# A change to a kernel

A Trainium2 kernel in raw Bass. Each change is traced through the code before it is run; then its result is given, and at the end why.

## The inputs

From the reference program:

~~~python
kernel_name = 'mk_prb_d2_jaxref_r8_49e8df'
~~~

The reference program's inputs, by name, type and shape:

~~~text
L0_attn_x: float32 [16, 256, 128]
L0_attn_Wqkv: float32 [384, 128]
L0_attn_Wout: float32 [128, 128]
L0_ffn_wg: float32 [128, 8]
L0_ffn_W: float32 [8, 128, 128]
L0_ffn_b: float32 [8, 128]
L1_attn_Wqkv: float32 [384, 128]
L1_attn_bqkv: float32 [384]
L1_attn_Wout: float32 [128, 128]
L1_attn_bout: float32 [128]
L1_attn_Wgate: float32 [128, 128]
L1_attn_bgate: float32 [128]
L1_attn_pos_bias: float32 [38, 16]
L1_ffn_gate_w: float32 [128, 8]
L1_ffn_gate_b: float32 [8]
L1_ffn_w1: float32 [8, 128, 512]
L1_ffn_b1: float32 [8, 512]
L1_ffn_w2: float32 [8, 512, 128]
L1_ffn_b2: float32 [8, 128]
L1_ffn_ws1: float32 [128, 512]
L1_ffn_bs1: float32 [512]
L1_ffn_ws2: float32 [512, 128]
L1_ffn_bs2: float32 [128]
~~~

## The kernel

This version passes the check below. Parts that the changes do not touch are left out, as marked.

~~~python
from contextlib import ExitStack
import concourse.bass as bass
from concourse import mybir
F32 = mybir.dt.float32
BF16 = mybir.dt.bfloat16
I32 = mybir.dt.int32
ALU = mybir.AluOpType
ACT = mybir.ActivationFunctionType
AX = mybir.AxisListType
P = 128
B, T, D = 16, 256, 128
H, DK = 16, 8
NT = B * T // P
ST = 4
NS = NT // ST
SC = ST * P
E = 8
# ... lines 18 to 31 left out
LINE = 640
# ... lines 33 to 43 stand in the diff
            return ctx.enter_context(nc.sbuf_tensor(name, shape, dt))
# ... lines 45 to 51 stand in the diff
        flip = sb("flip", [P, P])
# ... lines 53 to 56 left out
        bcol = sb("bcol", [P, E * HC + HC + 3])
# ... lines 58 to 62 left out
        bdiag1 = sb("bdiag1", [4 * E + 1, ST, D])
        upper = sb("upper", [P, P])
        ones_sq = sb("ones_sq", [P, P])
        rank8 = sb("rank8", [P, E])
# ... lines 67 to 78 stand in the diff
        comb_s = sb("comb_s", [P, ST, E])
        combT = sb("combT", [4 * E + 1, P])
        acc = [sb(f"acc{i}", [P, ST, D]) for i in range(2)]
# ... lines 82 to 87 stand in the diff
        brow = egraw[0:E * HC + HC + 3, 0:P]
        eg = [sb(f"eg{u}", [P, T]) for u in range(2)]
# ... lines 90 to 103 left out
        xn = sb("xn", [P, ST, D])
        xnT = sb("xnT", [P, SC])
# ... lines 106 to 114 left out
        wide = [sb(f"wide{q}", [P, 4 * LW]) for q in range(4)]
# ... lines 116 to 118 left out
        psS = [ctx.enter_context(nc.psum_tensor(f"psS{i}", [P, 2, 512], F32)) for i in range(2)]
        psN = [ctx.enter_context(nc.psum_tensor(f"psN{i}", [P, 512], F32)) for i in range(2)]
        psA = ctx.enter_context(nc.psum_tensor("psA", [P, 512], F32))
        psB = ctx.enter_context(nc.psum_tensor("psB", [P, 512], F32))
# ... lines 123 to 125 left out
        newt, xn_done, xn_turned, xnT_done, xnT_kept = sem("newt"), sem("xn_done"), sem("xn_turned"), sem("xnT_done"), sem("xnT_kept")
        q_ps, k_ps, v_ps = sem("q_ps"), sem("k_ps"), sem("v_ps")
        hi_done, rest_done, mid_done, lo_done = sem("hi_done"), sem("rest_done"), sem("mid_done"), sem("lo_done")
        v_out, logits_out, vpad_done = sem("v_out"), sem("logits_out"), sem("vpad_done")
# ... lines 130 to 133 left out
        stored = sem("stored")
        masks_done, ones_done = sem("masks_done"), sem("ones_done")
        late_in, later_in, wt1_ps, wt1_done = sem("late_in"), sem("later_in"), sem("wt1_ps"), sem("wt1_done")
        lines_done, lines_in, tables_in = sem("lines_done"), sem("lines_in"), sem("tables_in")
        pos_in, key_ps, key_done = sem("pos_in"), sem("key_ps"), sem("key_done")
        query_ps, query_done, table_copied = sem("query_ps"), sem("query_done"), sem("table_copied")
        routing, loc_ps, route_exp, comb_done = sem("routing"), sem("loc_ps"), sem("route_exp"), sem("comb_done")
        stat_in, comb_s_done, combT_ps, combT_done = sem("stat_in"), sem("comb_s_done"), sem("combT_ps"), sem("combT_done")
        bias_ps, mix_ps, mixed, x1_kept = sem("bias_ps"), sem("mix_ps"), sem("mixed"), sem("x1_kept")
# ... lines 143 to 155 stand in the diff
            body(base, True, False)
            with engine.Fori(base + 1, base + NS - 1) as s:
                body(s, False, False)
            body(base + NS - 1, False, True)
        def spread_over(t, pattern):
            return bass.AP(tensor=t[:].tensor, offset=t[:].offset, ap=pattern)
        x_tiles = x.rearrange("b (t p) d -> p (b t) d", p=P)
        @block.sync
        def _(sp):
            sp.dma_start(X[:, 0:ST, :], x_tiles[:, 0:ST, :]).then_inc(x_first, 16)
            sp.dma_start(pbT[:], pos_bias.rearrange("o h -> h o"), allow_slow_non_contiguous=True).then_inc(pos_in, 16)
            sp.dma_start(wraw[:, 0:3, :], wqkv0.rearrange("(c p) d -> p c d", p=P)).then_inc(w_in, 16)
# ... lines 168 to 173 stand in the diff
                sp.dma_start(dst, src).then_inc(later_in, 16)
# ... lines 175 to 177 left out
            for i in range(2):
                late(acc[i][:], w_exp0[4 * i:4 * i + 4].rearrange("e f h -> f e h"))
            late(brow[0:E * HC, :], b1.rearrange("e (c p) -> (e c) p", p=P))
# ... lines 181 to 196 stand in the diff
                    for r, i in enumerate(which):
                        sp.dma_start(to[u][DK * r:DK * (r + 1), :, :],
                                     scr[i][:, u * T:(u + 1) * T].rearrange("(h d) t -> d h t", d=DK))\
# ... lines 200 to 203 left out
            by_key = bass.AP(tensor=scr_line.tensor, offset=scr_line.offset + T - (P - 1), ap=[[1, P], [LINE, H], [1, T]])
            sp.dma_start(btab[:, :, P:QW], by_key).then_inc(tables_in, 16)
            by_query = bass.AP(tensor=scr_line.tensor, offset=scr_line.offset + H * LINE + LINE - 2 * T,
# ... lines 207 to 215 stand in the diff
            later(wv1[:, P:P + E], gate_w)
            later(ws1_sb[:], ws1)
            later(ws2_sb[:], ws2.rearrange("(c p) n -> p c n", p=P))
            for t in range(ST):
                later(bdiag0[E * t:E * (t + 1), t, :], b_exp0)
                later(bdiag1[E * t:E * (t + 1), t, :], b2)
                later(bdiag1[4 * E:4 * E + 1, t, :], bs2.rearrange("(a n) -> a n", a=1))
            def body(s, first, last):
# ... lines 224 to 237 stand in the diff
            def load_maxima(u, n):
# ... lines 239 to 249 stand in the diff
            load_maxima(0, 0)
            def body1(s, first, last):
                if not last:
                    sp.wait_ge(mix_ps, E * (s - NS + 1))
# ... lines 254 to 260 stand in the diff
                if not last:
                    load_maxima(0, 2 * (s - NS) + 2)
# ... lines 263 to 279 stand in the diff
            pool.memset(ident[:], 0.0).then_inc(consts, 1)
            pool.memset(diagcap[:], CLIP_HI).then_inc(consts, 1)
            pool.memset(flip[:], 0.0).then_inc(consts, 1)
            pool.memset(ones_sq[:], 1.0).then_inc(consts, 1)
            pool.wait_ge(consts, 4)
            pool.affine_select(out=ident[:], in_=ident[:], compare_op=ALU.not_equal, fill=1.0, base=0,
                               pattern=[[-1, P]], channel_multiplier=1).then_inc(masks_done, 1)
            pool.affine_select(out=upper[:], in_=ones_sq[:], compare_op=ALU.is_gt, fill=0.0, base=0,
                               pattern=[[1, P]], channel_multiplier=-1).then_inc(masks_done, 1)
            pool.affine_select(out=flip[:], in_=flip[:], compare_op=ALU.not_equal, fill=1.0, base=-(P - 1),
                               pattern=[[1, P]], channel_multiplier=1).then_inc(masks_done, 1)
            both = diagcap[:].rearrange("p (a n) -> p a n", a=2)
            pool.affine_select(out=both, in_=both, compare_op=ALU.is_ge, fill=0.0, base=0,
                               pattern=[[0, 2], [1, P]], channel_multiplier=-1).then_inc(masks_done, 1)
# ... lines 294 to 299 stand in the diff
                pool.memset(qs[u][:].bitcast(F32)[0:SROWS], 0.0)
# ... lines 301 to 345 left out
            def body1(s, first, last):
# ... lines 347 to 351 left out
                gates(s + 1, 0, 2 * s + 1)
# ... lines 353 to 358 stand in the diff
                if layer[0]:
                    return x1[:, t, :]
                return X[:, bass.ds(step * ST + t, 1), :].rearrange("p a d -> p (a d)")
            layer = [0]
            def moments_of(step):
                for t in range(ST):
                    dve.bn_stats(stats[:, t, :], tokens(step, t)).then_inc(stat_done, 1)
                dve.wait_ge(stat_done, (step + 1) * ST)
# ... lines 367 to 369 left out
                dve.wait_ge(mom_done, (step + 1) * ST)
                dve.tensor_scalar(var_eps[:], moments[:, :, 1], EPS, None, ALU.add).then_inc(var_done, 1)
            def normalise(step):
                dve.wait_ge(pow_done, step + 1)
                dve.tensor_tensor(newton[:], rstd0[:], rstd0[:], ALU.mult).then_inc(newt, 1)
                dve.wait_ge(newt, 4 * step + 1)
                dve.tensor_tensor(newton[:], newton[:], var_eps[:], ALU.mult).then_inc(newt, 1)
                dve.wait_ge(newt, 4 * step + 2)
                dve.tensor_scalar(newton[:], newton[:], -0.5, 1.5, ALU.mult, ALU.add).then_inc(newt, 1)
# ... lines 379 to 384 stand in the diff
                last.then_inc(xn_done, 1)
            def split(step):
                for n, (w, ps) in enumerate((("q", psA), ("k", psB))):
                    dve.wait_ge(hi_done, 2 * step + n + 1)
                    if layer[0]:
                        dve.scalar_tensor_tensor(out=rest[w][:], in0=ps[:], scalar=bqkg[:, n:n + 1], in1=parts[w][0][:],
                                                 op0=ALU.add, op1=ALU.subtract).then_inc(rest_done, 1)
                    else:
                        dve.tensor_tensor(rest[w][:], ps[:], parts[w][0][:], ALU.subtract).then_inc(rest_done, 1)
# ... lines 394 to 477 left out
            count = [0]
            def link(instruction):
                count[0] += 1
                instruction.then_inc(routing, 1)
                dve.wait_ge(routing, count[0])
            def wide3(t):
                return spread_over(t, [[NT, P], [1, NT], [0, E]])
            def first_of(onehot, top, logits):
                ranks = spread_over(rank8, [[E, P], [0, NT], [1, E]])
                link(dve.tensor_tensor(onehot, logits, wide3(top), ALU.is_equal))
                link(dve.tensor_tensor(onehot, onehot, ranks, ALU.mult))
                link(dve.tensor_reduce(out=rs[3][:], in_=onehot, axis=AX.X, op=ALU.max))
                link(dve.tensor_tensor(onehot, onehot, wide3(rs[3]), ALU.is_equal))
            dve.wait_ge(logits_out, 2 * NS)
# ... lines 492 to 495 left out
            link(dve.tensor_tensor(rt[1], logit0[:], wide3(rs[0]), ALU.subtract))
            dve.wait_ge(route_exp, 1)
            link(dve.tensor_reduce(out=rs[1][:], in_=rt[1], axis=AX.X, op=ALU.add))
# ... lines 499 to 514 stand in the diff
            dve.wait_ge(comb_done, 1)
            layer[0] = 1
            def pick(at):
                dve.tensor_copy(comb_s[:], comb[:, bass.ds(at * ST, ST), :]).then_inc(comb_s_done, 1)
            def experts(at, dst):
# ... lines 520 to 525 left out
                for e in range(E):
                    ps = psA if e % 2 else psB
# ... lines 528 to 555 left out
            def negate(n):
# ... lines 557 to 566 left out
                dve.tensor_tensor(mparts[:, :, 2, :], mrest[:], mparts[:, :, 1, :], ALU.subtract).then_inc(neg_done, 1)
# ... lines 568 to 574 left out
            split(NS)
# ... lines 576 to 581 stand in the diff
                    pick(s - NS + 1)
# ... lines 583 to 586 left out
                    add_out_1(s - NS - 1)
# ... lines 588 to 596 stand in the diff
                    split(s + 1)
# ... lines 598 to 608 left out
            def add_layer1(u, at):
                dve.wait_ge(out_ps, 2 * (at + NS) + u + 1)
                dve.wait_ge(x1_kept, 16 * (at + 1))
                ps = psB if u else psA
                dst = X[:, bass.ds(ST * at + 2 * u, 2), :]
                dve.tensor_tensor(dst, dst, ps[:, 0:2 * D].rearrange("p (t d) -> p t d", t=2), ALU.add).then_inc(x_done, 1)
# ... lines 615 to 617 left out
                add_layer1(1, at)
# ... lines 619 to 665 stand in the diff
            act.activation(wT0[:].rearrange("p c d -> p (c d)"), psA[:], ACT.Copy).then_inc(wt_done, 1)
# ... lines 667 to 744 left out
            def combT_out(n):
                act.wait_ge(combT_ps, n + 1)
                if not (isinstance(n, int) and n == 0):
                    act.wait_ge(bias_ps, n)
                act.activation(combT[0:4 * E, :], psA[0:4 * E, 0:P], ACT.Copy).then_inc(combT_done, 1)
# ... lines 750 to 768 left out
            def body1(s, first, last):
                exps1(s, 0, 0)
# ... lines 771 to 776 stand in the diff
                exps1(s, 0, 3)
# ... lines 778 to 783 left out
                    maxima_out(0, 2 * (s - NS) + 2, s)
# ... lines 785 to 806 stand in the diff
# ... lines 807 to 944 left out
# ... lines 945 to 953 stand in the diff
                if q > 0:
                    pe.wait_ge(biased, n + 8 * u + 2 * q + half - 1)
                elif u == 0 and not first:
                    pe.wait_ge(biased, n + half - 1)
# ... lines 958 to 975 left out
            def turn_maxima(n):
# ... lines 977 to 981 left out
                for qt in range(2):
# ... lines 983 to 991 stand in the diff
            def experts(at):
                bias_and_comb(at, bdiag0)
                pe.wait_ge(stat_in, 16 * (at + 1))
                for e in range(E):
                    ps = psA if e % 2 else psB
                    if e == 1:
                        pe.wait_ge(bias_added, at + 1)
# ... lines 999 to 1029 left out
            def body1(s, first, last):
# ... lines 1031 to 1041 left out
                if not last:
                    if not first:
                        pe.wait_ge(x_done, 2 * s - 1)
# ... lines 1045 to 1050 stand in the diff
                    pe.wait_ge(mixed, E * (at + 2))
# ... lines 1052 to 1079 left out
            steps(pe, body1, NS)
# ... lines 1081 to 1122 stand in the diff
        "L1_ffn_bs2"]
# ... lines 1124 to 1137 left out
~~~

## The check

Each version is built for the chip and then run in the instruction-level simulator with its race detector on. The run must end, and the outputs must be finite and agree with the reference within bounds. A version can fail by a data race, a semaphore race, a deadlock, NaN or inf, wrong values, a read of memory that it has not written, or a refusal by the build. The simulator fills memory that was never written with NaN and refuses most reads of bytes that still belong to an earlier tile.

## Change 1, to the kernel above

~~~diff
--- before.py
+++ after.py
@@ -33,11 +33,17 @@
 HID = 512
 HC = HID // P
 LW = 4 * P
+SLOTS = 2 * P
+BLOCKS = 2 * B * T // SLOTS + E
+FRONT = NS // 2
 def build(nc, x, wqkv0, wout0, wg0, w_exp0, b_exp0, wqkv1, bqkv1, wout1, bout1, wgate1, bgate1, pos_bias,
           gate_w, gate_b, w1, b1, w2, b2, ws1, bs1, ws2, bs2, out):
     scr_q = nc.dram_tensor("scr_q", (3, P, SC), BF16, kind="Internal").ap()
     scr_k = nc.dram_tensor("scr_k", (3, P, SC), BF16, kind="Internal").ap()
     scr_line = nc.dram_tensor("scr_line", (2, H, LINE), F32, kind="Internal").ap()
+    scr_x = nc.dram_tensor("scr_x", (2 * NS, P, SC), F32, kind="Internal").ap()
+    x_slots = nc.dram_tensor("x_slots", (BLOCKS * SLOTS, D), F32, kind="Internal").ap()
+    y_slots = nc.dram_tensor("y_slots", (BLOCKS * SLOTS, D), F32, kind="Internal").ap()
     ctx = ExitStack()
     with ctx:
         def sb(name, shape, dt=F32):
@@ -45,7 +51,7 @@
         def sem(name):
             return ctx.enter_context(nc.semaphore(name))
         X = sb("X", [P, NT, D])
-        XNT = sb("XNT", [P, NT * P])
+        XN = sb("XN", [P, NT, D])
         logit0 = sb("logit0", [P, NT, E])
         ident = sb("ident", [P, P])
         ident16 = sb("ident16", [P, P], BF16)
@@ -67,12 +73,27 @@
         tables = sb("tables", [P, H * QW + H * T])
         btab = tables[:, 0:H * QW].rearrange("p (h c) -> p h c", h=H)
         btabq = tables[:, H * QW:H * (QW + T)].rearrange("p (h c) -> p h c", h=H)
-        w1_sb = tables[:, 0:E * HID].rearrange("p (e n) -> p e n", e=E)
-        w2_sb = tables[:, E * HID:2 * E * HID].rearrange("p (e c n) -> p e c n", e=E, c=HC)
+        at, block_bufs = 0, {}
+        for name, width in (("x", 2 * D), ("w1", HID), ("w2", HC * D), ("xT", SLOTS), ("y", 2 * D), ("b1", HC)):
+            for u in range(2):
+                block_bufs[name, u] = tables[:, at:at + width]
+                at += width
+        picked = tables[:, 0:2 * NT * D].rearrange("p (t k d) -> p t k d", k=2, d=D)
         ws1_sb = sb("ws1_sb", [P, HID])
         ws2_sb = sb("ws2_sb", [P, HC, D])
         pbT = sb("pbT", [H, len(OFFSETS)])
         lines = tables[0:H, 0:2 * LINE].rearrange("h (a c) -> h a c", a=2)
+        slot0 = sb("slot0", [P, E])
+        steps16 = sb("steps16", [P, B * T // SLOTS])
+        numbers = sb("numbers", [P, BLOCKS])
+        many = sb("many", [P, E, B * T // SLOTS])
+        filled = sb("filled", [P, E])
+        n_blocks = sb("n_blocks", [P, E])
+        ends = [sb(f"ends{i}", [P, E]) for i in range(2)]
+        passed = sb("passed", [P, BLOCKS, E])
+        block_e = sb("block_e", [P, BLOCKS])
+        block_at = sb("block_at", [P, BLOCKS], I32)
+        slots_at = sb("slots_at", [P, 2, NT], I32)
         xstat = sb("xstat", [P, SC])
         wraw = xstat[:].rearrange("p (c n) -> p c n", c=4)
         comb = sb("comb", [P, NT, E])
@@ -82,6 +103,7 @@
         x1 = acc[1]
         routes = sb("routes", [P, 3 * NT * E])
         rt = [routes[:, i * NT * E:(i + 1) * NT * E].rearrange("p (t e) -> p t e", e=E) for i in range(3)]
+        rt += [xstat[:, i * NT * E:(i + 1) * NT * E].rearrange("p (t e) -> p t e", e=E) for i in range(2)]
         wraw1 = routes[:, 0:5 * P].rearrange("p (c n) -> p c n", c=5)
         rs = [sb(f"rs{i}", [P, NT]) for i in range(4)]
         egraw = sb("egraw", [P, SC])
@@ -143,13 +165,17 @@
         gate_ps, eg_out, eg_done = sem("gate_ps"), sem("eg_out"), sem("eg_done")
         ranked, maxed, neg_done, negT_ps, negT_done = sem("ranked"), sem("maxed"), sem("neg_done"), sem("negT_ps"), sem("negT_done")
         neg_step, gated, lined, bias_added = sem("neg_step"), sem("gated"), sem("lined"), sem("bias_added")
-        y_banks = [psN[0], psN[1], psB]
-        ONEHOT_AT, SHIFTED_AT, SECOND_AT = 5, 6, 29
+        ONEHOT_AT, SHIFTED_AT, SECOND_AT, BOTH_AT = 5, 6, 30, 29
         WT1 = 6
         LATE, LATER = 9, 18
         m_in = [sem("m_in0"), sem("m_in1")]
         biased, exp1_done = sem("biased"), sem("exp1_done")
-        w_exp_in = [sem(f"w_exp_in{i}") for i in range(4)]
+        xn_kept, both_ps, slots_done, table_done = sem("xn_kept"), sem("both_ps"), sem("slots_done"), sem("table_done")
+        spare_in, slots_in = sem("spare_in"), sem("slots_in")
+        x_in, w2_in, y_stored, picked_in = ([sem(f"{n}{u}") for u in range(2)] for n in ("x_in", "w2_in", "y_stored", "picked_in"))
+        xb_turned, xb_done, b1_done, hidb_ps = sem("xb_turned"), sem("xb_done"), sem("b1_done"), sem("hidb_ps")
+        gelub_done, yb_ps, yb_done, summed = sem("gelub_done"), sem("yb_ps"), sem("yb_done"), sem("summed")
+        first_added = sem("first_added")
         hid_ps, gelu_done, y_ps, y_used = sem("hid_ps"), sem("gelu_done"), sem("y_ps"), sem("y_used")
         block = ctx.enter_context(nc.Block())
         def steps(engine, body, base=0):
@@ -168,6 +194,7 @@
             sp.dma_start(wraw[:, 3, :], wout0).then_inc(w_in, 16)
             sp.dma_start(wv0[:, P:P + E], wg0).then_inc(w_in, 16)
             sp.dma_start(X[:, ST:NT, :], x_tiles[:, ST:NT, :]).then_inc(x_rest, 16)
+            layer = [0]
             def late(dst, src):
                 sp.dma_start(dst, src).then_inc(late_in, 16)
             def later(dst, src):
@@ -181,16 +208,16 @@
             late(brow[E * HC:E * HC + HC, :], bs1.rearrange("(c p) -> c p", p=P))
             late(brow[E * HC + HC:E * HC + HC + 2, :], bqkv1[0:2 * P].rearrange("(c p) -> c p", p=P))
             late(brow[E * HC + HC + 2:E * HC + HC + 3, :], bgate1.rearrange("(c p) -> c p", p=P))
-            def spread(step, at, read=None):
+            def spread(step):
                 sp.wait_ge(hi_done, 2 * (step + 1))
                 sp.wait_ge(mid_done, 2 * (step + 1))
                 sp.wait_ge(lo_done, 2 * (step + 1))
                 for scr, w in ((scr_q, "q"), (scr_k, "k")):
                     for i in range(3):
                         sp.dma_start(scr[i], parts[w][i][:]).then_inc(scratch_in, 16)
-                if read is not None:
-                    sp.wait_ge(stat_in, read)
-                sp.dma_start(XNT[:, bass.ds(at * SC, SC)], xnT[:]).then_inc(xnT_kept, 16)
+                sp.dma_start(scr_x[bass.ds(step, 1)].rearrange("a p n -> (a p) n"), xnT[:]).then_inc(xnT_kept, 16)
+                if layer[0]:
+                    sp.dma_start(XN[:, bass.ds((step - NS) * ST, ST), :], xn[:]).then_inc(xn_kept, 16)
                 sp.wait_ge(scratch_in, 96 * (step + 1))
             def load(u):
                 for scr, to, which in ((scr_q, qs, Q_PARTS), (scr_k, ks, K_PARTS)):
@@ -207,9 +234,11 @@
                                ap=[[1, P], [LINE, H], [1, T]])
             sp.dma_start(btabq, by_query).then_inc(tables_in, 16)
             sp.wait_ge(consts, 7)
-            spread(0, 0)
+            spread(0)
             load(0)
             load(1)
+            sp.dma_start(x_slots.rearrange("(a p) d -> p a d", p=P),
+                         spread_over(ones_sq, [[P, P], [0, BLOCKS * SLOTS // P], [1, D]])).then_inc(spare_in, 16)
             later(bias_v[:, 0:P], bqkv1[2 * P:3 * P].rearrange("(a n) -> a n", a=1))
             later(bias_v[:, P:P + E], gate_b.rearrange("(a n) -> a n", a=1))
             later(bias_o[:], bout1.rearrange("(a n) -> a n", a=1))
@@ -224,14 +253,14 @@
                 if last:
                     return
                 sp.wait_ge(qk_in[1], 192 * (s + 1))
-                spread(s + 1, s + 1)
+                spread(s + 1)
                 sp.wait_ge(scored, 16 * s + 8)
                 load(0)
                 sp.wait_ge(scored, 16 * s + 16)
                 load(1)
             steps(sp, body)
             def fetch(at):
-                sp.dma_start(xstat[:], XNT[:, bass.ds(at * SC, SC)]).then_inc(stat_in, 16)
+                sp.dma_start(xstat[:], scr_x[bass.ds(at, 1)].rearrange("a p n -> (a p) n")).then_inc(stat_in, 16)
             def keep(at):
                 sp.wait_ge(mixed, E * (at + 1))
                 sp.dma_start(X[:, bass.ds(at * ST, ST), :], x1[:]).then_inc(x1_kept, 16)
@@ -239,11 +268,12 @@
                 sp.wait_ge(negT_done, n + 1)
                 for i in range(3):
                     sp.dma_start(qs[u][SROWS + i:SROWS + i + 1, :, :], mT[H * i:H * (i + 1), :]).then_inc(m_in[u], 16)
+            layer[0] = 1
             sp.wait_ge(xnT_kept, 16 * NS)
             fetch(0)
             keep(0)
             sp.wait_ge(qk_in[1], 192 * NS)
-            spread(NS, 0, 16)
+            spread(NS)
             sp.wait_ge(scored, 16 * NS)
             load(0)
             load(1)
@@ -254,7 +284,7 @@
                     fetch(s - NS + 1)
                     keep(s - NS + 1)
                     sp.wait_ge(qk_in[1], 192 * (s + 1))
-                    spread(s + 1, s - NS + 1, 16 * (s - NS + 2))
+                    spread(s + 1)
                     sp.wait_ge(scored, 16 * s + 8)
                     load(0)
                 load_maxima(1, 2 * (s - NS) + 1)
@@ -263,17 +293,50 @@
                     sp.wait_ge(scored, 16 * s + 16)
                     load(1)
             steps(sp, body1, NS)
+            def fetch_shared(step):
+                sp.wait_ge(hid_ps, HC * step)
+                fetch(NS + step)
+            def load_block(j, u):
+                e = sp.value_load(block_at[0:1, bass.ds(j, 1)], min_val=0, max_val=E - 1)
+                if not (isinstance(j, int) and j < 2):
+                    sp.wait_ge(hidb_ps, HC * (j - 1))
+                sp.dma_start(block_bufs["x", u].rearrange("p (a d) -> p a d", a=2),
+                             x_slots[bass.ds(j * SLOTS, SLOTS), :].rearrange("(a p) d -> p a d", p=P)).then_inc(x_in[u], 16)
+                sp.dma_start(block_bufs["w1", u], w1[bass.ds(e, 1)].rearrange("a p n -> (a p) n")).then_inc(x_in[u], 16)
+                if not (isinstance(j, int) and j < 2):
+                    sp.wait_ge(yb_ps, j - 1)
+                sp.dma_start(block_bufs["w2", u].rearrange("p (c n) -> p c n", c=HC),
+                             w2[bass.ds(e, 1)].rearrange("a (c p) n -> p (a c) n", p=P)).then_inc(w2_in[u], 16)
+            def store_block(j, u):
+                sp.wait_ge(yb_done, j + 1)
+                sp.dma_start(y_slots[bass.ds(j * SLOTS, SLOTS), :].rearrange("(a p) d -> p a d", p=P),
+                             block_bufs["y", u].rearrange("p (a d) -> p a d", a=2)).then_inc(y_stored[u], 16)
+            sp.wait_ge(xnT_kept, 32 * NS)
+            sp.wait_ge(table_done, 1)
+            fetch(NS)
+            with sp.Fori(1, FRONT) as s:
+                fetch_shared(s)
             sp.wait_ge(maxed, 16 * NS)
             sp.wait_ge(biased, 16 * NS)
-            for i in range(4):
-                sp.dma_start(w1_sb[:, 2 * i:2 * i + 2, :], w1[2 * i:2 * i + 2].rearrange("e p n -> p e n")).then_inc(w_exp_in[i], 16)
-                for e in (2 * i, 2 * i + 1):
-                    sp.dma_start(w2_sb[:, e, :, :], w2[e].rearrange("(c p) n -> p c n", p=P)).then_inc(w_exp_in[i], 16)
+            sp.wait_ge(slots_in, 32 * NT)
+            load_block(0, 0)
+            load_block(1, 1)
+            with sp.Fori(0, BLOCKS // 2 - 1) as i:
+                for u in range(2):
+                    load_block(2 * i + u + 2, u)
+                    store_block(2 * i + u, u)
+            for u in range(2):
+                store_block(BLOCKS - 2 + u, u)
+            fetch_shared(FRONT)
             out_tiles = out.rearrange("b (t p) d -> p (b t) d", p=P)
-            def body2(s, first, last):
-                sp.wait_ge(y_used, (E + 1) * (s + 1))
+            def store(s):
+                sp.wait_ge(summed, s + 1)
                 sp.dma_start(out_tiles[:, bass.ds(s * ST, ST), :], acc[0][:]).then_inc(stored, 16)
-            steps(sp, body2)
+            with sp.Fori(0, NS - FRONT - 1) as s:
+                fetch_shared(FRONT + s + 1)
+                store(s)
+            with sp.Fori(NS - FRONT - 1, NS) as s:
+                store(s)
             sp.wait_ge(stored, 16 * NS)
         @block.gpsimd
         def _(pool):
@@ -294,6 +357,9 @@
             pool.wait_ge(masks_done, 1)
             pool.tensor_copy(ident16[:], ident[:]).then_inc(consts, 1)
             pool.memset(minus_half[:], -0.5).then_inc(consts, 1)
+            pool.iota(steps16[:], pattern=[[SLOTS, B * T // SLOTS]], base=0, channel_multiplier=0,
+                      allow_small_or_imprecise_dtypes=True)
+            pool.iota(numbers[:], pattern=[[1, BLOCKS]], base=0, channel_multiplier=0, allow_small_or_imprecise_dtypes=True)
             pool.memset(bdiag0[:], 0.0)
             pool.memset(bdiag1[:], 0.0)
             for u in range(2):
@@ -353,6 +419,23 @@
                 pad(s + 1, 1, 8 * s + 8)
                 gates(s + 1, 1, 2 * s + 2)
             steps(pool, body1, NS)
+            pool.wait_ge(xn_kept, 16 * NS)
+            pool.wait_ge(slots_done, 1)
+            pool.wait_ge(spare_in, 16)
+            for t in range(NT):
+                for k in range(2):
+                    pool.indirect_dma_start(x_slots, bass.IndirectOffsetOnAxis(ap=slots_at[:, k, t:t + 1], axis=0),
+                                            XN[:, t, :], None).then_inc(slots_in, 16)
+            for u in range(2):
+                pool.wait_ge(y_stored[u], 8 * BLOCKS)
+            for t in range(NT):
+                u, before = t // ST % 2, t // (2 * ST)
+                if t % ST == 0 and before:
+                    pool.wait_ge(picked_in[u], 32 * ST * before)
+                for k in range(2):
+                    pool.indirect_dma_start(picked[:, t, k, :], None, y_slots,
+                                            bass.IndirectOffsetOnAxis(ap=slots_at[:, k, t:t + 1], axis=0))\
+                        .then_inc(picked_in[u], 16)
         @block.vector
         def _(dve):
             def tokens(step, t):
@@ -379,6 +462,8 @@
                 dve.wait_ge(newt, 4 * step + 3)
                 dve.tensor_tensor(rstd[:], rstd0[:], newton[:], ALU.mult).then_inc(newt, 1)
                 dve.wait_ge(newt, 4 * step + 4)
+                if layer[0] and not (isinstance(step, int) and step == NS):
+                    dve.wait_ge(xn_kept, 16 * (step - NS))
                 for t in range(ST):
                     last = dve.tensor_scalar(xn[:, t, :], tokens(step, t),
                                              moments[:, t, 0:1], rstd[:, t:t + 1], ALU.subtract, ALU.mult)
@@ -499,16 +584,19 @@
             link(dve.reciprocal(rs[2][:], rs[1][:]))
             finish(1, B - 1)
             add_out(1, B - 1)
-            dve.wait_ge(loc_ps, 1)
+            def places(a, b, n_loc):
+                dve.wait_ge(loc_ps, n_loc)
+                dve.memset(rt[a][:, 0, :], 0.0)
+                link(dve.tensor_copy(rt[a][:, 1:NT, :], totals[:, 0:NT - 1, :]))
+                k = 1
+                while k < NT:
+                    dve.tensor_copy(rt[b][:, 0:k, :], rt[a][:, 0:k, :])
+                    link(dve.tensor_tensor(rt[b][:, k:NT, :], rt[a][:, k:NT, :], rt[a][:, 0:NT - k, :], ALU.add))
+                    a, b, k = b, a, 2 * k
+                link(dve.tensor_tensor(rt[b], psA[:, 0:NT * E].rearrange("p (t e) -> p t e", e=E), rt[a], ALU.add))
+                return a, b
             totals = psB[:, 0:NT * E].rearrange("p (t e) -> p t e", e=E)
-            dve.memset(rt[1][:, 0, :], 0.0)
-            link(dve.tensor_copy(rt[1][:, 1:NT, :], totals[:, 0:NT - 1, :]))
-            a, b, k = 1, 2, 1
-            while k < NT:
-                dve.tensor_copy(rt[b][:, 0:k, :], rt[a][:, 0:k, :])
-                link(dve.tensor_tensor(rt[b][:, k:NT, :], rt[a][:, k:NT, :], rt[a][:, 0:NT - k, :], ALU.add))
-                a, b, k = b, a, 2 * k
-            link(dve.tensor_tensor(rt[b], psA[:, 0:NT * E].rearrange("p (t e) -> p t e", e=E), rt[a], ALU.add))
+            a, b = places(1, 2, 1)
             link(dve.tensor_scalar(rt[b], rt[b], float(CAP), None, ALU.is_lt))
             link(dve.tensor_tensor(rt[b], rt[b], rt[0], ALU.mult))
             dve.tensor_tensor(comb[:], rt[b], wide3(rs[2]), ALU.mult).then_inc(comb_done, 1)
@@ -576,6 +664,51 @@
             for q in range(4):
                 maxima(0, q)
             negate(0)
+            def choose():
+                dve.wait_ge(logits_out, 4 * NS)
+                link(dve.tensor_reduce(out=rs[0][:], in_=logit0[:], axis=AX.X, op=ALU.max))
+                first_of(rt[0], rs[0], logit0[:])
+                link(dve.scalar_tensor_tensor(out=rt[1].rearrange("p t e -> p (t e)"), in0=rt[0].rearrange("p t e -> p (t e)"),
+                                              scalar=-1e38, in1=logit0[:].rearrange("p t e -> p (t e)"), op0=ALU.mult, op1=ALU.add))
+                link(dve.tensor_reduce(out=rs[1][:], in_=rt[1], axis=AX.X, op=ALU.max))
+                first_of(rt[2], rs[1], rt[1])
+                link(dve.tensor_tensor(rt[1], rt[0], rt[2], ALU.add))
+                assert count[0] == BOTH_AT, count[0]
+                link(dve.tensor_tensor(rs[1][:], rs[1][:], rs[0][:], ALU.subtract))
+                assert count[0] == SECOND_AT
+            def weights_and_slots():
+                a, b = places(3, 4, 2)
+                link(dve.tensor_tensor(filled[:], rt[a][:, NT - 1, :], totals[:, NT - 1, :], ALU.add))
+                M = B * T // SLOTS
+                link(dve.tensor_tensor(many[:], spread_over(filled, [[E, P], [1, E], [0, M]]),
+                                       spread_over(steps16, [[M, P], [0, E], [1, M]]), ALU.is_gt))
+                link(dve.tensor_reduce(out=n_blocks[:], in_=many[:], axis=AX.X, op=ALU.add))
+                link(dve.tensor_copy(ends[0][:], n_blocks[:]))
+                c, d, k = 0, 1, 1
+                while k < E:
+                    dve.tensor_copy(ends[d][:, 0:k], ends[c][:, 0:k])
+                    link(dve.tensor_tensor(ends[d][:, k:E], ends[c][:, k:E], ends[c][:, 0:E - k], ALU.add))
+                    c, d, k = d, c, 2 * k
+                link(dve.tensor_tensor(slot0[:], ends[c][:], n_blocks[:], ALU.subtract))
+                link(dve.tensor_scalar(slot0[:], slot0[:], float(SLOTS), None, ALU.mult))
+                link(dve.tensor_tensor(rt[b], rt[b], spread_over(slot0, [[E, P], [0, NT], [1, E]]), ALU.add))
+                for k, (onehot, at) in enumerate(((rt[0], rs[0]), (rt[2], rs[3]))):
+                    link(dve.tensor_tensor(rt[a], rt[b], onehot, ALU.mult))
+                    link(dve.tensor_reduce(out=at[:], in_=rt[a], axis=AX.X, op=ALU.add))
+                    last = dve.tensor_copy(slots_at[:, k, :], at[:])
+                last.then_inc(slots_done, 1)
+                link(dve.tensor_tensor(passed[:], spread_over(numbers, [[BLOCKS, P], [1, BLOCKS], [0, E]]),
+                                       spread_over(ends[c], [[E, P], [0, BLOCKS], [1, E]]), ALU.is_ge))
+                link(dve.tensor_reduce(out=block_e[:], in_=passed[:], axis=AX.X, op=ALU.add))
+                link(dve.tensor_scalar(block_e[:], block_e[:], float(E - 1), None, ALU.min))
+                dve.tensor_copy(block_at[:], block_e[:]).then_inc(table_done, 1)
+                dve.wait_ge(route_exp, 2)
+                link(dve.tensor_scalar(rs[0][:], rs[1][:], 1.0, None, ALU.add))
+                link(dve.reciprocal(rs[2][:], rs[0][:]))
+                link(dve.tensor_tensor(rs[1][:], rs[1][:], rs[2][:], ALU.mult))
+                link(dve.tensor_tensor(rt[0], rt[0], wide3(rs[2]), ALU.mult))
+                link(dve.tensor_tensor(rt[2], rt[2], wide3(rs[1]), ALU.mult))
+                dve.tensor_tensor(comb[:], rt[0], rt[2], ALU.add).then_inc(comb_done, 1)
             def body1(s, first, last):
                 n = 2 * (s - NS)
                 if not last:
@@ -588,9 +721,13 @@
                 if not last:
                     experts(s - NS + 1, x1)
                     moments_of(s + 1)
+                else:
+                    choose()
                 add_bias(s, 0, 2)
                 if not last:
                     normalise(s + 1)
+                else:
+                    weights_and_slots()
                 add_bias(s, 0, 3)
                 maxima(n + 1, 0)
                 if not last:
@@ -619,47 +756,75 @@
             steps(dve, body1, NS)
             finish(1, 2 * B - 1)
             add_out_1(NS - 1)
-            dve.wait_ge(logits_out, 4 * NS)
-            link(dve.tensor_reduce(out=rs[0][:], in_=logit0[:], axis=AX.X, op=ALU.max))
-            first_of(rt[0], rs[0], logit0[:])
-            link(dve.scalar_tensor_tensor(out=rt[1].rearrange("p t e -> p (t e)"), in0=rt[0].rearrange("p t e -> p (t e)"),
-                                          scalar=-1e38, in1=logit0[:].rearrange("p t e -> p (t e)"), op0=ALU.mult, op1=ALU.add))
-            link(dve.tensor_reduce(out=rs[1][:], in_=rt[1], axis=AX.X, op=ALU.max))
-            first_of(rt[2], rs[1], rt[1])
-            link(dve.tensor_tensor(rs[1][:], rs[1][:], rs[0][:], ALU.subtract))
-            assert count[0] == SECOND_AT
-            dve.wait_ge(route_exp, 2)
-            link(dve.tensor_scalar(rs[0][:], rs[1][:], 1.0, None, ALU.add))
-            link(dve.reciprocal(rs[2][:], rs[0][:]))
-            link(dve.tensor_tensor(rs[1][:], rs[1][:], rs[2][:], ALU.mult))
-            link(dve.tensor_tensor(rt[0], rt[0], wide3(rs[2]), ALU.mult))
-            link(dve.tensor_tensor(rt[2], rt[2], wide3(rs[1]), ALU.mult))
-            dve.tensor_tensor(comb[:], rt[0], rt[2], ALU.add).then_inc(comb_done, 1)
-            dve.wait_ge(comb_done, 2)
-            def body2(s, first, last):
-                if not first:
-                    dve.wait_ge(y_used, (E + 1) * s)
+            def shared(s):
+                dve.wait_ge(y_used, s)
                 dve.tensor_copy(comb_s[:], comb[:, bass.ds(s * ST, ST), :]).then_inc(comb_s_done, 1)
+                stream = X[:, bass.ds(s * ST, ST), :]
                 dve.wait_ge(bias_ps, NS + s + 1)
-                if not first:
+                dve.tensor_tensor(stream, psA[:].rearrange("p (t d) -> p t d", t=ST), stream, ALU.add).then_inc(bias_added, 1)
+                dve.wait_ge(bias_added, NS + s + 1)
+                dve.wait_ge(y_ps, s + 1)
+                dve.tensor_tensor(stream, psN[0][:].rearrange("p (t d) -> p t d", t=ST), stream, ALU.add).then_inc(y_used, 1)
+            def take_tokens(j, u):
+                dve.wait_ge(xb_turned, j + 1)
+                dve.tensor_copy(block_bufs["xT", u], (psB if u else psA)[:, 0:SLOTS]).then_inc(xb_done, 1)
+            def take_bias(j, u):
+                e = dve.value_load(block_at[0:1, bass.ds(j, 1)], min_val=0, max_val=E - 1)
+                if not (isinstance(j, int) and j < 2):
+                    dve.wait_ge(gelub_done, HC * (j - 1))
+                dve.tensor_tensor(block_bufs["b1", u], bcol[:, bass.ds(e * HC, HC)], ones_sq[:, 0:HC], ALU.mult).then_inc(b1_done, 1)
+            def take_result(j, u):
+                dve.wait_ge(yb_ps, j + 1)
+                if not (isinstance(j, int) and j < 2):
+                    dve.wait_ge(y_stored[u], 16 * ((j - u) // 2) if isinstance(j, int) else 16 * half_of[0])
+                dve.tensor_copy(block_bufs["y", u], psN[u][:, 0:2 * D]).then_inc(yb_done, 1)
+            with dve.Fori(0, FRONT) as s:
+                shared(s)
+            half_of = [None]
+            for j in range(2):
+                take_bias(j, j)
+            for j in range(2):
+                take_tokens(j, j)
+            for j in range(2):
+                take_tokens(j + 2, j)
+                take_result(j, j)
+                take_bias(j + 2, j)
+            with dve.Fori(1, BLOCKS // 2 - 1) as i:
+                half_of[0] = i
+                for u in range(2):
+                    take_tokens(2 * i + u + 2, u)
+                    take_result(2 * i + u, u)
+                    take_bias(2 * i + u + 2, u)
+            for u in range(2):
+                take_result(BLOCKS - 2 + u, u)
+            def combine(s, pair, u):
+                dve.wait_ge(picked_in[u], 32 * ST * (pair + 1))
+                if not (isinstance(s, int) and s == 0):
                     dve.wait_ge(stored, 16 * s)
-                dve.tensor_tensor(acc[0][:], psA[:].rearrange("p (t d) -> p t d", t=ST), X[:, bass.ds(s * ST, ST), :],
-                                  ALU.add).then_inc(bias_added, 1)
-                dve.wait_ge(bias_added, NS + s + 1)
-                for i in range(E + 1):
-                    y = y_banks[i % 3]
-                    dve.wait_ge(y_ps, (E + 1) * s + i + 1)
-                    if i == 0:
-                        dve.tensor_tensor(acc[0][:], acc[0][:], y[:].rearrange("p (t d) -> p t d", t=ST), ALU.add).then_inc(y_used, 1)
-                        dve.wait_ge(y_used, (E + 1) * s + 1)
-                        continue
-                    if i > 1:
-                        dve.wait_ge(y_used, (E + 1) * s + i)
+                for k in range(2):
                     for t in range(ST):
-                        last_one = dve.scalar_tensor_tensor(out=acc[0][:, t, :], in0=y[:, t * D:(t + 1) * D],
-                                                            scalar=comb_s[:, t, i - 1:i], in1=acc[0][:, t, :], op0=ALU.mult, op1=ALU.add)
-                    last_one.then_inc(y_used, 1)
-            steps(dve, body2)
+                        if k == 0:
+                            before = X[:, bass.ds(s * ST + t, 1), :].rearrange("p a d -> p (a d)")
+                        else:
+                            before = acc[0][:, t, :]
+                        done = dve.scalar_tensor_tensor(out=acc[0][:, t, :],
+                                                        in0=picked[:, bass.ds(s * ST + t, 1), k, :].rearrange("p a d -> p (a d)"),
+                                                        scalar=rs[2 - k][:, bass.ds(s * ST + t, 1)], in1=before,
+                                                        op0=ALU.mult, op1=ALU.add)
+                    done.then_inc(summed if k else first_added, 1)
+                    if k == 0:
+                        dve.wait_ge(first_added, s + 1)
+            dve.wait_ge(y_used, FRONT)
+            for s in range(2):
+                shared(FRONT + s)
+                combine(s, 0, s)
+            with dve.Fori(1, NS // 4) as i:
+                for u in range(2):
+                    shared(FRONT + 2 * i + u)
+                    combine(2 * i + u, i, u)
+            with dve.Fori(NS // 4, NS // 2) as i:
+                for u in range(2):
+                    combine(2 * i + u, i, u)
         @block.scalar
         def _(act):
             act.wait_ge(wt_ps, 1)
@@ -771,6 +936,9 @@
                 exps1(s, 0, 1)
                 if not last:
                     combT_out(s - NS + 1)
+                else:
+                    act.wait_ge(routing, SECOND_AT)
+                    act.activation(rs[1][:], rs[1][:], ACT.Exp).then_inc(route_exp, 1)
                 exps1(s, 0, 2)
                 if not last:
                     turn(s + 1, False)
@@ -785,22 +953,30 @@
                 for q in range(4):
                     exps1(s, 1, q)
             steps(act, body1, NS)
-            act.wait_ge(routing, SECOND_AT)
-            act.activation(rs[1][:], rs[1][:], ACT.Exp).then_inc(route_exp, 1)
-            def body2(s, first, last):
-                for i in range(E + 1):
-                    n = (E + 1) * s + i
-                    h = wide[i % 3][:].rearrange("p (c n) -> p c n", c=HC)
-                    at = E * HC if i == 0 else HC * (i - 1)
-                    for c in range(HC):
-                        act.wait_ge(hid_ps, HC * n + c + 1)
-                        if c == 0 and not (first and i < 3):
-                            act.wait_ge(y_ps, n - 2)
-                        act.activation(h[:, c, :], psS[c // 2][:, c % 2, :], ACT.Gelu, bias=bcol[:, at + c:at + c + 1])\
-                            .then_inc(gelu_done, 1)
-                    if i == 1:
-                        combT_out(NS + s)
-            steps(act, body2)
+            def shared(s):
+                combT_out(NS + s)
+                act.wait_ge(y_ps, s)
+                for c in range(HC):
+                    act.wait_ge(hid_ps, HC * s + c + 1)
+                    act.activation(wide[2][:, c * SC:(c + 1) * SC], psS[c // 2][:, c % 2, :], ACT.Gelu,
+                                   bias=bcol[:, E * HC + c:E * HC + c + 1]).then_inc(gelu_done, 1)
+            def blocks(j, u):
+                act.wait_ge(b1_done, j + 1)
+                if not (isinstance(j, int) and j < 2):
+                    act.wait_ge(yb_ps, j - 1)
+                for c in range(HC):
+                    act.wait_ge(hidb_ps, HC * j + 2 * (c // 2) + 2)
+                    act.activation(wide[u][:, c * SLOTS:(c + 1) * SLOTS], psS[u][:, c // 2, c % 2 * SLOTS:(c % 2 + 1) * SLOTS],
+                                   ACT.Gelu, bias=block_bufs["b1", u][:, c:c + 1]).then_inc(gelub_done, 1)
+            with act.Fori(0, FRONT) as s:
+                shared(s)
+            for j in range(2):
+                blocks(j, j)
+            with act.Fori(1, BLOCKS // 2) as i:
+                for u in range(2):
+                    blocks(2 * i + u, u)
+            with act.Fori(FRONT, NS) as s:
+                shared(s)
         @block.tensor
         def _(pe):
             pe.wait_ge(masks_done, 4)
@@ -945,9 +1121,11 @@
             out_project(1, B - 1)
             pe.wait_ge(routing, ONEHOT_AT)
             pe.wait_ge(x_done, B)
-            flat = rt[0].rearrange("p t e -> p (t e)")
-            pe.matmul(psA[:, 0:NT * E], upper[:], flat, start=True, stop=True)
-            pe.matmul(psB[:, 0:NT * E], ones_sq[:], flat, start=True, stop=True).then_inc(loc_ps, 1)
+            def count_tokens(chosen):
+                flat = chosen.rearrange("p t e -> p (t e)")
+                pe.matmul(psA[:, 0:NT * E], upper[:], flat, start=True, stop=True)
+                pe.matmul(psB[:, 0:NT * E], ones_sq[:], flat, start=True, stop=True).then_inc(loc_ps, 1)
+            count_tokens(rt[0])
             layer[0] = 1
             def bank_free1(s, u, q, half, first):
                 n = 16 * (s - NS)
@@ -983,9 +1161,12 @@
                     last = pe.matmul(psB[0:3 * H, qt * P:(qt + 1) * P],
                                      mparts[:, qt, :, :].rearrange("p a h -> p (a h)"), ident16[:], start=True, stop=True)
                 last.then_inc(negT_ps, 1)
-            def bias_and_comb(n, w):
+            def bias_and_comb(n, w=None):
                 pe.wait_ge(comb_s_done, n + 1)
                 pe.transpose(psA[0:4 * E, 0:P], comb_s[:].rearrange("p t e -> p (t e)"), ident[:]).then_inc(combT_ps, 1)
+                if w is not None:
+                    bias_product(n, w)
+            def bias_product(n, w):
                 pe.wait_ge(combT_done, n + 1)
                 rows = 4 * E + (w is bdiag1)
                 pe.matmul(psA[:], combT[0:rows, :], w[:].rearrange("k t d -> k (t d)"), start=True, stop=True).then_inc(bias_ps, 1)
@@ -1045,6 +1226,9 @@
                     else:
                         pe.wait_ge(negT_done, 1)
                     experts(at + 1)
+                else:
+                    pe.wait_ge(routing, BOTH_AT)
+                    count_tokens(rt[1])
                 score(s, 0, 2, first)
                 weigh(s, 0, 0, False)
                 if not last:
@@ -1081,42 +1265,67 @@
             weigh(2 * NS - 1, 1, 2, False)
             weigh(2 * NS - 1, 1, 3, False)
             out_project(1, 2 * B - 1)
-            def hidden(s, i, first):
-                n = (E + 1) * s + i
-                if first and i >= 1 and i % 2:
-                    pe.wait_ge(w_exp_in[i // 2], 48)
+            def shared(s):
+                bias_and_comb(NS + s)
+                pe.wait_ge(stat_in, 16 * (NS + s + 1))
+                pe.wait_ge(gelu_done, HC * s)
                 for c in range(HC):
-                    if not (first and i == 0):
-                        pe.wait_ge(gelu_done, HC * n + c - HC + 1)
-                    else:
-                        pe.wait_ge(biased, 16 * NS)
-                    w = ws1_sb[:, c * P:(c + 1) * P] if i == 0 else w1_sb[:, i - 1, c * P:(c + 1) * P]
-                    pe.matmul(psS[c // 2][:, c % 2, :], w, XNT[:, bass.ds(s * SC, SC)], start=True, stop=True).then_inc(hid_ps, 1)
-            def outputs(s, i, first):
-                n = (E + 1) * s + i
-                h = wide[i % 3][:].rearrange("p (c n) -> p c n", c=HC)
-                if not (first and i < 3):
-                    pe.wait_ge(y_used, n - 2)
-                pe.wait_ge(gelu_done, HC * (n + 1))
+                    pe.matmul(psS[c // 2][:, c % 2, :], ws1_sb[:, c * P:(c + 1) * P], xstat[:], start=True, stop=True).then_inc(hid_ps, 1)
+                bias_product(NS + s, bdiag1)
+                pe.wait_ge(gelu_done, HC * (s + 1))
+                pe.wait_ge(y_used, s)
                 for t in range(ST):
                     for c in range(HC):
-                        w = ws2_sb[:, c, :] if i == 0 else w2_sb[:, i - 1, c, :]
-                        last = pe.matmul(y_banks[i % 3][:, t * D:(t + 1) * D], h[:, c, t * P:(t + 1) * P], w,
-                                         start=(c == 0), stop=(c == HC - 1))
+                        last = pe.matmul(psN[0][:, t * D:(t + 1) * D], wide[2][:, c * SC + t * P:c * SC + (t + 1) * P],
+                                         ws2_sb[:, c, :], start=(c == 0), stop=(c == HC - 1))
                 last.then_inc(y_ps, 1)
-            pe.wait_ge(xnT_kept, 32 * NS)
+            def turn_block(j, u, pair):
+                pe.wait_ge(x_in[u], 32 * (pair + 1))
+                ps = psB if u else psA
+                for t in range(2):
+                    last = pe.transpose(ps[:, t * P:(t + 1) * P], block_bufs["x", u][:, t * D:(t + 1) * D], ident[:])
+                last.then_inc(xb_turned, 1)
+            def hidden(j, u):
+                pe.wait_ge(xb_done, j + 1)
+                for c in range(HC):
+                    pe.matmul(psS[u][:, c // 2, c % 2 * SLOTS:(c % 2 + 1) * SLOTS], block_bufs["w1", u][:, c * P:(c + 1) * P],
+                              block_bufs["xT", u], start=True, stop=True).then_inc(hidb_ps, 1)
+            def results(j, u, pair):
+                pe.wait_ge(w2_in[u], 16 * (pair + 1))
+                pe.wait_ge(gelub_done, HC * (j + 1))
+                if not (isinstance(j, int) and j < 2):
+                    pe.wait_ge(yb_done, j - 1)
+                for t in range(2):
+                    for c in range(HC):
+                        last = pe.matmul(psN[u][:, t * D:(t + 1) * D], wide[u][:, c * SLOTS + t * P:c * SLOTS + (t + 1) * P],
+                                         block_bufs["w2", u][:, c * D:(c + 1) * D], start=(c == 0), stop=(c == HC - 1))
+                last.then_inc(yb_ps, 1)
             pe.wait_ge(heads_done, 2 * B)
             pe.wait_ge(x_done, 2 * B)
-            def body2(s, first, last):
-                hidden(s, 0, first)
-                for i in range(1, E + 1):
-                    hidden(s, i, first)
-                    outputs(s, i - 1, first)
-                    if i == 1:
-                        pe.wait_ge(bias_added, NS + s)
-                        bias_and_comb(NS + s, bdiag1)
-                outputs(s, E, first)
-            steps(pe, body2)
+            pe.wait_ge(biased, 16 * NS)
+            shared(0)
+            with pe.Fori(1, FRONT) as s:
+                shared(s)
+            pe.wait_ge(y_used, FRONT)
+            pe.wait_ge(bias_added, NS + FRONT)
+            turn_block(0, 0, 0)
+            turn_block(1, 1, 0)
+            hidden(0, 0)
+            for j in range(2):
+                hidden(j + 1, 1 - j)
+                turn_block(j + 2, j, 1)
+                results(j, j, 0)
+            with pe.Fori(1, BLOCKS // 2 - 1) as i:
+                for u in range(2):
+                    hidden(2 * i + u + 1, 1 - u)
+                    turn_block(2 * i + u + 2, u, i + 1)
+                    results(2 * i + u, u, i)
+            hidden(BLOCKS - 1, 1)
+            results(BLOCKS - 2, 0, BLOCKS // 2 - 1)
+            results(BLOCKS - 1, 1, BLOCKS // 2 - 1)
+            pe.wait_ge(yb_done, BLOCKS)
+            with pe.Fori(FRONT, NS) as s:
+                shared(s)
 _INS = ["L0_attn_x", "L0_attn_Wqkv", "L0_attn_Wout", "L0_ffn_wg", "L0_ffn_W", "L0_ffn_b", "L1_attn_Wqkv", "L1_attn_bqkv",
         "L1_attn_Wout", "L1_attn_bout", "L1_attn_Wgate", "L1_attn_bgate", "L1_attn_pos_bias", "L1_ffn_gate_w",
         "L1_ffn_gate_b", "L1_ffn_w1", "L1_ffn_b1", "L1_ffn_w2", "L1_ffn_b2", "L1_ffn_ws1", "L1_ffn_bs1", "L1_ffn_ws2",
~~~

### Trace

1. The diff in order.
- Constants: SLOTS=256, BLOCKS=2·4096/256+8=40, FRONT=4 (NS=8, NT=32). New DRAM `scr_x`, `x_slots`, `y_slots`; `XNT` becomes `XN`.
- `tables` is re-carved into `block_bufs` and `picked`. Small tables are added. `rt[3]`, `rt[4]` lie in `xstat`. Semaphores are swapped.
- SP: `spread`, `fetch`, spare fill of `x_slots`, `load_block`, `store_block`, stores.
- Pool: two `iota`s, 64 scatters, 64 gathers.
- DVE: `xn_kept` wait, `places`, `choose`, `weights_and_slots`, block stages, `combine`.
- ACT: Exp moved into the last `body1`; `shared` and `blocks`.
- PE: `count_tokens` in the last `body1`, split `bias_and_comb`, block pipeline.

2. Routing counts. Old SECOND_AT was 29 with 12 links before it, so layer 0 has 17. `places` keeps 7 links (copy, five doublings, final add). `choose` has 1+4+1+1+4+1=12 links, giving 29=BOTH_AT, then 30=SECOND_AT. Both asserts hold. The `steps` wrapper calls the last body separately, so `choose` is traced once.

3. Can the early routing deadlock? DVE runs `choose` before `add_bias(s, 0, 2)`. PE waits 29 and counts before `score(s, 0, 2)`. ACT waits 30 after `exps1(s, 0, 1)`. DVE then needs `loc_ps` 2 and `route_exp` 2 after `add_bias(s, 0, 2)`. Each wait points to work already issuable. `choose` also needs `logits_out` 4·NS; the lines that increment it are left out, and nothing printed puts step 15's logits after this point.

4. Does `count_tokens(rt[1])` overwrite psA or psB in use? DVE calls `add_out_1(s - NS - 1)`, the last reader of the previous projection, before `choose`, so link 29 follows it. DVE reads totals only in `places` and `filled`; later maxima and head results come from DVE instructions after that. The counted `rt[1]` is not rewritten, because `places(3, 4, 2)` uses other tiles.

5. `rt[3]`, `rt[4]` fill `xstat` exactly: 2·256=512 columns. PE's last read there is `experts(7)`, whose products DVE consumed in the preceding body. SP's `fetch(NS)` waits `table_done`, after every use of `rt[a]` and `rt[b]`. Later `fetch_shared(s)` waits `hid_ps` 4s, so the step before has read `xstat`.

6. Slot arithmetic. `upper` counts earlier partitions strictly, and `rt[a]` holds the exclusive prefix over tiles. `many` sums `filled > 256m` for m=0..15, a ceiling of filled/256. The cumulative `ends` minus `n_blocks`, times 256, gives each start. At most 40 blocks are needed. Slots stay below 10240, exact in fp32, then cast to I32. `block_e` is clipped to 7.

7. Are `steps16` and `numbers` written before DVE reads them, as the iotas carry no increment? They precede memsets and the seventh `consts` increment, on which SP waits before `spread(0)`. All attention data reaching DVE in the last body descends from that wait. The Trainium skill's GPSIMD page says each core takes its instructions in turn and completion joins all eight cores, so the later increment covers them.

8. `XN`. `spread` copies `xn` after `lo_done`, downstream of normalisation. `normalise` from step NS+1 waits `xn_kept` 16·(step−NS): 16 at step 9, 112 at step 15. Pool waits 128 after eight copies. `scr_x` has 16 rows; layer-0 fetches use 0..7, shared fetches 8..15. The spare fill writes 128×80×128 elements, all 10240 rows, and Pool waits `spare_in` before scattering.

9. `block_bufs` total 2·(256+512+512+256+256+4)=3592 columns; `picked` takes 8192, inside the former w1/w2 aliases of 2·8·512=8192. SP waits `maxed` and `biased` before loading. DVE writes xT and b1 itself after its own bias additions. Gathers wait both `y_stored` at 320, which is 20 stores of 16 on each parity. The final store follows `yb_done`, `yb_ps` and `gelub_done`, so all block buffers are dead by then.

10. Pipeline by hand.
- Start: PE turns 0 and 1, does hidden 0, hidden 1, then `turn_block(2)` needing `x_in[0]`=64. SP loads block 2's x and w1 once `hidb_ps`≥4, before stopping for `yb_ps` 1; no cycle. Results 0 needs `gelub_done` 4.
- Middle, i=5, u=0: hidden 11, turn 12 (`x_in[0]` 224), results 10 (`w2_in[0]` 96, `yb_done` 9). DVE takes tokens 12, result 10 after `y_stored[0]` 80, then bias 12 after `gelub_done` 44.
- End: hidden 39, results 38 and 39, DVE waiting 16·19 before each result buffer.

Hidden 11 reuses psS[1] after results 9 waited `gelub_done` 40. Turn 12 follows hidden 11's `xb_done` 12, so psA's block 10 has been taken. ACT reads a psS bank only after both of its matmuls (`hidb_ps` 2 or 4). Sequential starts in one psN bank leave finished columns intact, as the Trainium skill's PSUM page says only bits are cleared.

11. DVE's `value_load` of `block_at` has no `table_done` wait. Is it ordered? After that copy come further links, each waiting on a later DVE instruction, and the remaining attention waits. The removed `comb_done` 2 wait is covered likewise: biases added after `comb` feed ACT, PE and finally the `out_ps` that DVE awaits.

12. `shared`. DVE waits `y_used` s before writing `comb_s`, and PE waits its increment before psA. PE transposes, issues hidden matmuls, then waits `combT_done`; ACT does `combT_out` first. On re-entry, `yb_done` 40 frees psA, psS and psN[0], while `y_used` 4 and `bias_added` 12 guard the opposite change.

13. Output. Pool's per-parity wait 128·before keeps groups distinct; `combine` waits 128·(pair+1). `rs[2]` weights the first choice, `rs[1]` the second. DVE finishes shared 4..7 through i=1, then combines 4..7. SP fetches 5, 6, 7 interleaved with stores 0, 1, 2, then stores 3..7; DVE waits `stored` 16s before reusing `acc[0]`. No circular wait appears.

14. Space: the new small tiles add 688 words, 2752 bytes per partition, while XN equals XNT. The total cannot be formed from the printed lines.

15. The riskiest new access is the gather into `picked` over live block buffers, closed by `pool.wait_ge(y_stored[u], 8 * BLOCKS)`. Next is the unprinted timing of the last logits. No fault is established, so the forecast is a pass, with some doubt left for the build's treatment of indirect DMAs and register-indexed operands.

Verdict before the run: it passes the check (chance of passing: 77 in 100).

### Result

The version passed the check.

## Why change 1 passed

A near version deadlocked:

~~~text
DeadlockException: Deadlock detected!
simulate(): machine quiescent with 15 timeline(s) still parked — deadlock:
  Core 0: DVE waits for SP, SP waits for PE, PE waits for DVE.
  The program has branches, so an instruction said to be still to come may never run.
  Core 0: DVE is stuck at I-2934 (TensorScalarPtr, kernel.py:806): stored (Sem136) is 0 and mus
~~~

From that version to this one:

~~~diff
--- before.py
+++ after.py
@@ -328,10 +328,14 @@
             for u in range(2):
                 store_block(BLOCKS - 2 + u, u)
-            with sp.Fori(FRONT, NS) as s:
-                fetch_shared(s)
+            fetch_shared(FRONT)
             out_tiles = out.rearrange("b (t p) d -> p (b t) d", p=P)
-            with sp.Fori(0, NS) as s:
+            def store(s):
                 sp.wait_ge(summed, s + 1)
                 sp.dma_start(out_tiles[:, bass.ds(s * ST, ST), :], acc[0][:]).then_inc(stored, 16)
+            with sp.Fori(0, NS - FRONT - 1) as s:
+                fetch_shared(FRONT + s + 1)
+                store(s)
+            with sp.Fori(NS - FRONT - 1, NS) as s:
+                store(s)
             sp.wait_ge(stored, 16 * NS)
         @block.gpsimd
~~~

The tail is where it could most easily have deadlocked. `acc[0]` is a single output buffer, so `combine(1)` waits for `stored` at 16. That increment comes from SP, which also fetches `xstat` for PE.

In the near version SP ran `with sp.Fori(FRONT, NS) as s:` with `fetch_shared(s)` before any store. By the code, `fetch_shared(7)` waits for `hid_ps` 28. PE has issued only `shared(0)` to `shared(5)`, so the count is 24. In `shared(6)` PE waits for `comb_s_done` 15, which DVE raises in its own `shared(6)`, after `combine(1)`. DVE is parked there with `stored` at 0. The message gives the same ring, "DVE waits for SP, SP waits for PE, PE waits for DVE", and names `stored` at 0. The SP and PE waits are read from the code.

Here each `fetch_shared(FRONT + s + 1)` is followed by `store(s)`. `fetch_shared(5)` needs `hid_ps` 20, which `shared(4)` supplies; `combine(0)` gives `summed` 1, and `store(0)` raises `stored` to 16. `fetch_shared(6)` needs 24 and `fetch_shared(7)` 28, both reached before the store that DVE next needs.

The rule, from the code: no engine's queue may put a wait ahead of the instruction that its supplier needs first.

On a chip. No chip run of this version is shown, and a pass in the simulator leaves that open.

The trace in hindsight. Step 13 decided it: it found stores 0, 1, 2 interleaved with the fetches and the `stored` 16s wait. It closed with "No circular wait appears" and no `hid_ps` or `comb_s_done` values; 20, 24 and 28 against `shared(4)`, `shared(5)` and `shared(6)` bear it out. No step in it fails. Steps 3 and 7 rest in part on left-out lines: the `logits_out` increments and the seventh `consts` increment. Step 15 ranked the gather into `picked` above this ring. The pass settles, for the simulator, the doubts about late logits, indirect DMAs and register-indexed operands.

To carry over. When one queue both feeds a pipeline and drains its single output buffer, run its waits in order with numbers, and check that each feed's wait can be met before the drain queued behind it.
